# A change to a kernel

A Trainium2 kernel in raw Bass for eight cores. Each change is traced through the code before it is run; then its result is given, and at the end why.

## The inputs

The reference program's inputs, by name, type and shape, before any split over the cores:

~~~text
L0_attn_x: float32 [1, 8192, 2048]
L0_attn_Wq: float32 [2048, 2048]
L0_attn_Wk: float32 [512, 2048]
L0_attn_Wv: float32 [512, 2048]
L0_attn_Wo: float32 [2048, 2048]
L0_ffn_W_router: float32 [2048, 8]
L0_ffn_W_gate: float32 [2048, 5504]
L0_ffn_W_up: float32 [2048, 5504]
L0_ffn_W_down: float32 [5504, 2048]
L0_ffn_sA_gate: float32 [2048, 8]
L0_ffn_sB_gate: float32 [8, 5504]
L0_ffn_sA_up: float32 [2048, 8]
L0_ffn_sB_up: float32 [8, 5504]
L0_ffn_sA_down: float32 [5504, 8]
L0_ffn_sB_down: float32 [8, 2048]
L0_ffn_A_gate: float32 [8, 2048, 8]
L0_ffn_B_gate: float32 [8, 8, 5504]
L0_ffn_A_up: float32 [8, 2048, 8]
L0_ffn_B_up: float32 [8, 8, 5504]
L0_ffn_A_down: float32 [8, 5504, 8]
L0_ffn_B_down: float32 [8, 8, 2048]
L0_ffn_expert_bias: float32 [8]
~~~

## The kernel

This version passes the check below. Parts that the changes do not touch are left out, as marked.

~~~python
# ... lines 1 to 3 stand in the diff
import concourse.bass as bass
import concourse.mybir as mybir
from concourse.bass_utils import run_bass_kernel_spmd
F32 = mybir.dt.float32
BF16 = mybir.dt.bfloat16
AF = mybir.ActivationFunctionType
ALU = mybir.AluOpType
AX = mybir.AxisListType
BF = ml_dtypes.bfloat16
D = 2048
NT = 8192
NCORE = 8
TPC = NT // NCORE
NMY = TPC // 128
NALL = NT // 128
NH = 16
NKV = 4
HD = 128
KV = 512
DFF = 5504
NDFF = DFF // 128
NCB = D // 128
# ... lines 26 to 29 left out
C_EPS_LN = 0
C_EPS_RMS = 1
C_QBIAS = 2
C_VNEPS = 4
RMS_EPS = float(np.finfo(np.float32).eps)
class Tally:
    def __init__(self):
        self.n = 0
    def up(self):
        self.n += 1
        return 1
def build():
    nc = bass.Bass("TRN2", target_bir_lowering=False, dynamic_dma_scratch_size=8192)
    x_my = nc.dram_tensor("x_my", [NT, D], F32, kind="ExternalInput").ap()
    wq_r = nc.dram_tensor("wq_r", [NH, 128, D], F32, kind="ExternalInput").ap()
    wk_r = nc.dram_tensor("wk_r", [NKV, 128, D], F32, kind="ExternalInput").ap()
    wvT = nc.dram_tensor("wvT", [D, KV], F32, kind="ExternalInput").ap()
    woT = nc.dram_tensor("woT", [D, D], F32, kind="ExternalInput").ap()
    wg_r = nc.dram_tensor("wg_r", [NDFF, 128, D], F32, kind="ExternalInput").ap()
    wu_r = nc.dram_tensor("wu_r", [NDFF, 128, D], F32, kind="ExternalInput").ap()
    wd = nc.dram_tensor("wd", [DFF, D], F32, kind="ExternalInput").ap()
    rup = nc.dram_tensor("rup", [D, 152], F32, kind="ExternalInput").ap()
    vbg = nc.dram_tensor("vbg", [72, DFF], F32, kind="ExternalInput").ap()
    vbu = nc.dram_tensor("vbu", [72, DFF], F32, kind="ExternalInput").ap()
    udn = nc.dram_tensor("udn", [DFF, 72], F32, kind="ExternalInput").ap()
# ... lines 55 to 62 stand in the diff
    dnd = [nc.dram_tensor(f"dnd{i}", [4, 512], F32, kind="Internal").ap() for i in range(2)]
    rdd = [nc.dram_tensor(f"rdd{i}", [1, 512], F32, kind="Internal").ap() for i in range(2)]
    ctx = ExitStack()
    def ps(st, name, shape, dt):
        return st.enter_context(nc.psum_tensor(name, shape, dt))
    def sem(name):
        return ctx.enter_context(nc.semaphore(name))
    def at(off, name, shape, dt):
        return nc.alloc_sbuf_tensor_at(name, shape, dt, offset=off)
    CONST0 = 8320
    R0 = CONST0 + 1792
# ... lines 74 to 76 left out
    eye_sb = at(CONST0, "eye_sb", [128, 128], BF16)
    ones_sb = at(CONST0 + 288, "ones_sb", [128, 128], BF16)
    consts_sb = at(CONST0 + 1056, "consts_sb", [128, 8], F32)
    lnA = [at(CONST0 + 1120 + 32 * i, f"lnA{i}", [128, 8], F32) for i in range(4)]
    rv4 = [at(CONST0 + 1248 + 32 * i, f"rv4_{i}", [128, 4], F32) for i in range(2)]
    nshift = at(CONST0 + 1344, "nshift", [128, 8], F32)
    bst1 = at(CONST0 + 1376, "bst1", [128, 24], F32)
    bst2 = at(CONST0 + 1472, "bst2", [128, 24], F32)
    ln1 = [at(CONST0 + 1568 + 32 * i, f"ln1_{i}", [128, 8], F32) for i in range(2)]
    ln2 = [at(CONST0 + 1632 + 32 * i, f"ln2_{i}", [128, 8], F32) for i in range(2)]
    ln3 = [at(CONST0 + 1696 + 32 * i, f"ln3_{i}", [128, 8], F32) for i in range(2)]
    ebias_sb = at(CONST0 + 1760, "ebias_sb", [128, 8], F32)
    wv_sb = at(R0, "wv_sb", [128, NCB * KV], BF16)
# ... lines 90 to 99 stand in the diff
    xown = lambda cb: KVp[:, cb // 4, 2048 + (cb % 4) * TPC: 2048 + (cb % 4 + 1) * TPC]
    wqb = lambda h: KVp[:, h, 6144:8192] if h < 4 else KVp[:, 4 + (h - 4) // 3, 2048 * ((h - 4) % 3 + 1):2048 * ((h - 4) % 3 + 2)]
    vnh = lambda t: KVp[:, t, 1024:1536]
    vnT_own = KVp[:, :, 1536:2048]
    YT_sb = at(R0, "YT_sb", [128, NH * TPC], BF16)
    qth = [at(R0 + 32768 + 2048 * i, f"qth{i}", [128, TPC], BF16) for i in range(2)]
    vnT_sb = at(R0 + 36864, "vnT_sb", [128, NKV * TPC], BF16)
    P_sb = [at(R0 + 45056 + 3072 * i, f"P_sb{i}", [128, 1536], BF16) for i in range(8)]
    pacc_sb = at(R0 + 69632, "pacc_sb", [128, 1536], F32)
    phl_sb = at(R0 + 75776, "phl_sb", [128, 1024], BF16)
# ... lines 110 to 147 left out
    tp_ps = [ps(aC, f"tp_ps{i}", [128, 1024], BF16) for i in range(2)]
    kq_ps = [ps(aC, f"kq_ps{i}", [128, 512], F32) for i in range(3)]
    ssq_ps = ps(aC, "ssq_ps", [128, 512], F32)
    vnT_ps = ssq_ps[:, 0:256].bitcast(BF16)
    v_ps = [ps(aC, f"v_ps{i}", [128, KV], F32) for i in range(2)]
# ... lines 153 to 166 left out
    gu0 = [ps(d1P, f"gu0_{i}", [128, 512], F32) for i in range(2)]
    gps, ups = [gu0[0], gu1[0]], [gu0[1], gu1[1]]
    t2_ps = ps(d1P, "t2_ps", [72, TPC], F32)
    d1P.close()
# ... lines 171 to 182 stand in the diff
    vn_stored = sem("vn_stored")
    q_stored = [sem(f"q_stored{i}") for i in range(2)]
    qth_in = [sem("qth_in0"), sem("qth_in1")]
    vn_in = sem("vn_in")
    s_done, e_done, dn_done = sem("s_done"), sem("e_done"), sem("dn_done")
    pv_done, y_done, yraw_done = sem("pv_done"), sem("y_done"), sem("yraw_done")
    pacc_done, phl_done, dnc_done, yv_done = sem("pacc_done"), sem("phl_done"), sem("dnc_done"), sem("yv_done")
    dnd_out, dred_in, rc_done, rdd_out, rdn_in = sem("dnd_out"), sem("dred_in"), sem("rc_done"), sem("rdd_out"), sem("rdn_in")
    dot_done, dot_read, corr_done = sem("dot_done"), sem("dot_read"), sem("corr_done")
    xr_in = [sem("xr_in0"), sem("xr_in1")]
    wo_in, wo_done = sem("wo_in"), sem("wo_done")
    c_var, c_rstd, x2c_done, x2_stored = sem("c_var"), sem("c_rstd"), sem("x2c_done"), sem("x2_stored")
    c2_var, c2_neg = sem("c2_var"), sem("c2_neg")
    xn2_done, x2tp_done, xn2T_done = sem("xn2_done"), sem("x2tp_done"), sem("xn2T_done")
    rup_in, lora_in = sem("rup_in"), sem("lora_in")
    r_mm, lex_done, tgu_done = sem("r_mm"), sem("lex_done"), sem("tgu_done")
    tgT_mm, tgT_done = sem("tgT_mm"), sem("tgT_done")
    wgu_in = [sem(f"wgu_in{i}") for i in range(4)]
    gu_done, silu_done, hid_done, t2_done = sem("gu_done"), sem("silu_done"), sem("hid_done"), sem("t2_done")
    t2s_done = sem("t2s_done")
    wd_in = [sem(f"wd_in{i}") for i in range(13)]
    dch_done, q_done, ffn_done, fst_done = sem("dch_done"), sem("q_done"), sem("ffn_done"), sem("fst_done")
    x2_in = [sem(f"x2_in{i}") for i in range(3)]
    d_var, d_neg, d_rstd, out_done, out_stored = sem("d_var"), sem("d_neg"), sem("d_rstd"), sem("out_done"), sem("out_stored")
    dve_seq = sem("dve_seq")
    act_seq = sem("act_seq")
    SEQ = [(n, nh) for nh in range(2) for n in range(3)] + [(n, nh) for n in range(3, NDFF) for nh in range(2)]
    LAST = {n: max(s for s, k in enumerate(SEQ) if k[0] == n) for n in range(NDFF)}
    NS = len(SEQ)
    NB = NALL // 4
    JOBS = [("k", b, j) for b in range(4) for j in range(NKV)] + [("q", hf, h) for h in range(NH) for hf in range(2)] \
        + [("k", b, j) for b in range(4, NB) for j in range(NKV)]
    JOB = {k: i for i, k in enumerate(JOBS)}
# ... lines 216 to 228 stand in the diff
    tiles = lambda X: range(3 * X, min(3 * X + 3, NKT))
    DVE_X, ROUNDS, DOTS = [], {}, {}
    LAST_X = [(NALL * u + NALL - 1) // 3 for u in range(NU)]
    for u in range(NU):
        xa_ = (NALL * u + 2) // 3
        inside = list(range(xa_, (NALL * u + NALL) // 3))
        DVE_X.append([inside[i] for i in (3, 4, 6, 7, 9, 10, 12, 13, 15, 16)])
# ... lines 236 to 243 left out
    assert sorted(T for u, ks, a, z in ROUNDS.values() for T in ks) == \
        [T for T in range(NKT) if T // 3 not in DVE_X[T // NALL]]
    ROUND_N = {X: i + 1 for i, X in enumerate(sorted(ROUNDS))}
    UNIT_R = [ROUND_N[LAST_X[u]] for u in range(NU)]
    SUMMED = {T // 3: ROUND_N[X] for X in sorted(ROUNDS) for T in ROUNDS[X][1]}
    ADDED = {X: NADD * u + max(k, 1) for u in range(NU) for k, X in enumerate(DVE_X[u])}
    USED = {X: X + 1 for X in range(NX)}
    Y_N = {u: i + 1 for i, u in enumerate(u for u in range(NU) if u % 3 != 2)}
# ... lines 252 to 270 stand in the diff
        s.wait_ge(xn_done, NALL - 1)
        s.dma_start(out=qth[0][:, :], in_=qtd[:, 0:TPC]).then_inc(qth_in[0], 16)
        s.wait_ge(v_done, NALL)
        s.wait_ge(kq_done, len(JOBS))
        s.dma_start(out=vnT_sb[:, :], in_=vnd).then_inc(vn_in, 16)
        s.dma_start(out=qth[1][:, :], in_=qtd[:, TPC:2 * TPC]).then_inc(qth_in[1], 16)
        for u in range(NU):
# ... lines 278 to 282 left out
            if u == 24:
                for t in range(2):
                    s.dma_start(out=xa2[t][:, :], in_=x_my[t * 128:(t + 1) * 128, :]).then_inc(xr_in[t], 16)
# ... lines 286 to 293 left out
        for t in range(NMY):
# ... lines 295 to 297 left out
            if t + 2 < NMY:
                s.wait_ge(x2_stored, 16 * (t + 1))
                s.wait_ge(xn2_done, 2 * (t + 1))
                s.dma_start(out=xa2[b][:, :], in_=x_my[(t + 2) * 128:(t + 3) * 128, :]).then_inc(xr_in[b], 16)
# ... lines 302 to 311 left out
            if q + 3 < NMY:
                s.wait_ge(out_stored, 32 * (q + 1))
                s.dma_start(out=x2r[q % 3][:, :], in_=out[(q + 3) * 128:(q + 4) * 128, :]).then_inc(x2_in[q % 3], 16)
        s.wait_ge(out_stored, 32 * NMY)
# ... lines 316 to 325 stand in the diff
                        in_=rows(woT)[:, cq * 4:(cq + 1) * 4, :]).then_inc(wo_in, 16)
        def gate_up(n):
            g.dma_start(out=cat(wg_sb[n % 4][:, :], NCB), in_=rows(wg_r[n])).then_inc(wgu_in[n % 4], 16)
            g.dma_start(out=cat(wu_sb[n % 4][:, :], NCB), in_=rows(wu_r[n])).then_inc(wgu_in[n % 4], 16)
        def down(n):
            j, ch = divmod(n, NCH)
            f0 = ch * 4
            nd = min(4, NDFF - f0)
            g.dma_start(out=cat(wdq_sb[n % 13][:, 0:nd * 512], nd),
# ... lines 335 to 338 left out
        g.dma_start(out=cat(rup_sb[:, :], NCB), in_=rows(rup)).then_inc(rup_in, 16)
        g.dma_start(out=vbg_sb[:, :], in_=vbg).then_inc(lora_in, 16)
        g.dma_start(out=vbu_sb[:, :], in_=vbu).then_inc(lora_in, 16)
        g.dma_start(out=cat(udn_sb[:, :], NDFF), in_=rows(udn)).then_inc(lora_in, 16)
# ... lines 343 to 357 left out
            down(n)
    def vector(v):
        dv = Tally()
        def x_stats(t):
# ... lines 362 to 368 stand in the diff
            v.bn_aggr(st[:, 0:2], bst1[:, :]).then_inc(a_var, 1)
            v.wait_ge(a_var, t + 1)
            v.tensor_scalar(st[:, 4:5], st[:, 0:1], -1.0, None, ALU.mult).then_inc(a_neg, 1)
# ... lines 372 to 389 stand in the diff
            if kind == "k":
                if b == 3:
                    v.wait_ge(vn_stored, 16)
                dst = KVh[:, j, b * 512:(b + 1) * 512]
            else:
                k = i - Q0
                if k >= 2:
                    v.wait_ge(q_stored[k % 2], 16 * (k // 2))
                dst = qst[k % 2][:, :]
            v.tensor_tensor(dst, kq_ps[i % 3][:, :], rr_sb[:, :], ALU.mult).then_inc(ssq_free, 1)
        def vn_scale(t):
            v.wait_ge(vsq_done, t + 1)
            v.tensor_reduce(rv4[t % 2][:, :], cat(qst[t % 2][:, :], NKV), AX.X, ALU.add).then_inc(vred_done, 1)
            v.wait_ge(rv_done, t + 1)
            r = rv4[t % 2][:, :].rearrange("p (h o) -> p h o", o=1).broadcast_to([128, NKV, 128])
            v.tensor_tensor(cat(vnh(t), NKV), cat(v_ps[t % 2][:, :], NKV), r, ALU.mult).then_inc(vnh_done, 1)
        def vnT_out(t):
# ... lines 407 to 413 stand in the diff
        x_stats(2)
# ... lines 415 to 449 stand in the diff
            return vnT_sb[:, (h // NKV) * TPC + qb * 512: (h // NKV) * TPC + (qb + 1) * 512]
        def unit_end(u):
            if u % 3 == 2:
                v.wait_ge(pv_done, USED[LAST_X[u]])
# ... lines 454 to 465 left out
            v.tensor_tensor(yraw_sb[:, :], yraw_sb[:, :], dv_sb[:, :], ALU.subtract).then_inc(dve_seq, dv.up())
        def inverse(u):
            v.wait_ge(dred_in, 16 * (u + 1))
            v.tensor_reduce(rc_sb[:, 0:4], dred_sb[:, :].rearrange("p (r c) -> p c r", r=4), AX.X, ALU.add).then_inc(dve_seq, dv.up())
            v.wait_ge(dve_seq, dv.n)
            v.reciprocal(rc_sb[:, 4:8], rc_sb[:, 0:4]).then_inc(rc_done, 1)
        def divide(u):
            h, qb = divmod(u, 2)
            v.wait_ge(rdn_in, 16 * (u + 1))
            v.wait_ge(dve_seq, dv.n)
            v.tensor_tensor(YT_sb[:, h * TPC + qb * 512: h * TPC + (qb + 1) * 512], yraw_sb[:, :], rdn_sb[:, :],
                            ALU.mult).then_inc(corr_done, 1)
        for u in range(NU):
# ... lines 479 to 495 left out
            for k in range(1, 3):
                v.tensor_tensor(pacc_sb[:, 0:512], pacc_sb[:, 0:512], pacc_sb[:, k * 512:(k + 1) * 512], ALU.add).then_inc(dve_seq, dv.up())
                v.wait_ge(dve_seq, dv.n)
            v.tensor_copy(phl_sb[:, 0:512], pacc_sb[:, 0:512]).then_inc(dve_seq, dv.up())
            v.wait_ge(dve_seq, dv.n)
            v.tensor_tensor(phl_sb[:, 512:1024], pacc_sb[:, 0:512], phl_sb[:, 0:512], ALU.subtract).then_inc(phl_done, 1)
        unit_end(NU - 1)
        inverse(NU - 1)
        divide(NU - 1)
        def router(t):
# ... lines 506 to 511 stand in the diff
            v.reciprocal(r_sc[b][:, :], r_sc[b][:, :]).then_inc(dve_seq, dv.up())
            v.wait_ge(dve_seq, dv.n)
            v.tensor_tensor(r_bi[b][:, :], r_sc[b][:, :], ebias_sb[:, :], ALU.add).then_inc(dve_seq, dv.up())
            v.wait_ge(dve_seq, dv.n)
            v.max(r_mx[b][:, :], r_bi[b][:, :]).then_inc(dve_seq, dv.up())
            v.wait_ge(dve_seq, dv.n)
            v.scalar_tensor_tensor(r_bi[b][:, :], r_bi[b][:, :], r_mx[b][:, 1:2], r_sc[b][:, :],
                                   ALU.is_ge, ALU.mult).then_inc(dve_seq, dv.up())
            v.wait_ge(dve_seq, dv.n)
            v.tensor_reduce(r_sum[b][:, 0:1], r_bi[b][:, :], AX.X, ALU.add).then_inc(dve_seq, dv.up())
            v.wait_ge(dve_seq, dv.n)
            v.tensor_scalar(r_sum[b][:, 1:2], r_sum[b][:, 0:1], 1e-8, None, ALU.add).then_inc(dve_seq, dv.up())
            v.wait_ge(dve_seq, dv.n)
            v.reciprocal(r_sum[b][:, 2:3], r_sum[b][:, 1:2]).then_inc(dve_seq, dv.up())
            v.wait_ge(dve_seq, dv.n)
            v.tensor_scalar(r_w9[b][:, 1:9], r_bi[b][:, :], r_sum[b][:, 2:3], 0.125, ALU.mult, ALU.mult).then_inc(dve_seq, dv.up())
            v.wait_ge(dve_seq, dv.n)
# ... lines 529 to 536 left out
        for t in range(NMY):
            b = t % 2
            for oc in range(4):
                v.wait_ge(wo_done, 4 * t + oc + 1)
                v.bn_stats(bst1[:, 6 * oc:6 * oc + 6], cps[(4 * t + oc) % 6][:, :]).then_inc(dve_seq, dv.up())
                if oc == 0 and t >= 2:
                    router(t - 2)
            v.wait_ge(dve_seq, dv.n)
# ... lines 545 to 550 left out
            def stats(oc):
                v.wait_ge(x2c_done, 4 * t + oc + 1)
                v.bn_stats(bst2[:, 6 * oc:6 * oc + 6], xa2[b][:, oc * 512:(oc + 1) * 512]).then_inc(dve_seq, dv.up())
# ... lines 554 to 561 left out
            v.wait_ge(dve_seq, dv.n)
# ... lines 563 to 577 left out
        for j in range(NQ):
            for q in range(NMY):
                b = q % 2
                v.wait_ge(ffn_done, j * NMY + q + 1)
                v.bn_stats(bst3[:, q * 24 + 6 * j:q * 24 + 6 * j + 6],
                           ffn_sb[:, q * D + j * 512: q * D + (j + 1) * 512]).then_inc(fst_done, 1)
                if j == NQ - 1:
# ... lines 585 to 590 left out
                    for hf in range(2):
                        x2 = x2r[q % 3][:, hf * 1024:(hf + 1) * 1024]
                        v.tensor_scalar(x2, x2, 1.0, ln3[b][:, 5:6], ALU.mult, ALU.add).then_inc(dve_seq, dv.up())
                        v.wait_ge(dve_seq, dv.n)
                        v.scalar_tensor_tensor(x2, ffn_sb[:, q * D + hf * 1024: q * D + (hf + 1) * 1024], ln3[b][:, 3:4],
                                               x2, ALU.mult, ALU.add).then_inc(out_done, 1)
    def scalar(a):
        ac = Tally()
        def rstd(dst, src, tmp, scale, eps):
            a.activation(tmp, src, AF.Ln, scale=scale, bias=eps).then_inc(act_seq, ac.up())
            a.wait_ge(act_seq, ac.n)
            return a.activation(dst, tmp, AF.Exp, scale=-0.5)
        ln_eps = consts_sb[:, C_EPS_LN:C_EPS_LN + 1]
        rms_eps = consts_sb[:, C_EPS_RMS:C_EPS_RMS + 1]
        def x_norm(t):
            if t >= NALL:
                return
            st = lnA[t % 4]
            a.wait_ge(a_var, t + 1)
            rstd(st[:, 3:4], st[:, 1:2], st[:, 2:3], 1.0, ln_eps).then_inc(act_seq, ac.up())
            a.wait_ge(a_neg, t + 1)
# ... lines 612 to 619 stand in the diff
            if t < NMY:
                a.activation(qst[t % 2][:, :], v_ps[t % 2][:, :], AF.Square).then_inc(vsq_done, 1)
            elif t < NMY + 4:
# ... lines 623 to 629 stand in the diff
        def square(i):
            a.wait_ge(kq_done, i + 1)
            if i >= 2:
                a.wait_ge(ssq_done, i - 1)
            a.activation(sq_sb[i % 2][:, :], kq_ps[i % 3][:, :], AF.Square).then_inc(sq_done, 1)
        def root(i):
            a.wait_ge(ssq_done, i + 1)
            a.activation(ssq_ps[:, :], ssq_ps[:, :], AF.Ln, scale=1.0 / HD, bias=rms_eps).then_inc(act_seq, ac.up())
            a.wait_ge(act_seq, ac.n)
            if JOBS[i][0] == "q":
# ... lines 640 to 687 stand in the diff
                if X - 8 in ADDED:
                    a.wait_ge(pacc_done, ADDED[X - 8])
                    a.wait_ge(pv_done, USED[X - 8])
                else:
                    a.wait_ge(dn_done, SUMMED[X - 8])
            n = 512 * len(tiles(X))
            a.activation(P_sb[X % 8][:, 0:n], S_ps[X % 2][:, 0:n], AF.Exp).then_inc(e_done, 1)
        def router_exp(t):
# ... lines 696 to 698 left out
            a.activation(r_ex[t % 2][:, :], rps[:, 0:8], AF.Exp, scale=-1.0).then_inc(lex_done, 1)
        def factors_out(t):
            a.wait_ge(tgT_mm, t + 1)
            a.activation(cat(tgu_sb[:, :], 3)[:, :, t * 128:(t + 1) * 128], cat(tgT_ps, 3), AF.Copy).then_inc(tgT_done, 1)
        def xn2T_out(t, r):
            a.wait_ge(x2tp_done, 2 * t + r + 1)
            a.activation(cat(xn2T[:, :], NCB)[:, r * 8:(r + 1) * 8, t * 128:(t + 1) * 128], cat(ctp[:, :], 8),
                         AF.Copy).then_inc(xn2T_done, 1)
        for t in range(NMY):
# ... lines 708 to 718 left out
            rstd(ln2[b][:, 3:4], ln2[b][:, 1:2], ln2[b][:, 2:3], 1.0, ln_eps).then_inc(act_seq, ac.up())
            a.wait_ge(c2_neg, t + 1)
            a.wait_ge(act_seq, ac.n)
            a.activation(ln2[b][:, 5:6], ln2[b][:, 4:5], AF.Copy, scale=ln2[b][:, 3:4]).then_inc(act_seq, ac.up())
# ... lines 723 to 725 left out
            for hf in range(2):
                a.activation(xn2b[:, hf * 1024:(hf + 1) * 1024], xa2[b][:, hf * 1024:(hf + 1) * 1024], AF.Identity,
                             scale=ln2[b][:, 3:4], bias=ln2[b][:, 5:6]).then_inc(xn2_done, 1)
# ... lines 729 to 744 left out
        for j in range(NQ):
            for q in range(NMY):
                a.wait_ge(q_done, j * NMY + q + 1)
                a.activation(ffn_sb[:, q * D + j * 512: q * D + (j + 1) * 512], ops[q][:, :], AF.Copy).then_inc(ffn_done, 1)
                if j == NQ - 1:
# ... lines 750 to 753 left out
                    rstd(ln3[b][:, 3:4], ln3[b][:, 1:2], ln3[b][:, 2:3], 1.0, ln_eps).then_inc(act_seq, ac.up())
                    a.wait_ge(d_neg, q + 1)
                    a.wait_ge(act_seq, ac.n)
                    a.activation(ln3[b][:, 5:6], ln3[b][:, 4:5], AF.Identity, scale=ln3[b][:, 3:4],
                                 bias=nshift[:, q:q + 1]).then_inc(d_rstd, 1)
    def tensor(te):
        def x_transposes(t):
            if t >= NALL:
# ... lines 762 to 769 stand in the diff
                mm.then_inc(xtr_done, 1)
        def v_mm(t):
            if t >= 2:
# ... lines 773 to 787 stand in the diff
            te.wait_ge(vnh_done, t + 1)
            if FREED["vn", t] >= 2:
                te.wait_ge(ssq_free, FREED["vn", t] - 1)
            for j in range(NKV):
                mm = te.transpose(vnT_ps[:, j * 128:(j + 1) * 128], vnh(t)[:, j * 128:(j + 1) * 128], eye_sb[:, :])
            mm.then_inc(vnt_done, 1)
        def job(i):
# ... lines 795 to 831 stand in the diff
            x_transposes(t + 3)
# ... lines 833 to 852 stand in the diff
                    continue
                kt = T % NALL
                if kt == 0 and u >= 1:
                    te.wait_ge(yraw_done, u)
                if T == 0:
                    te.wait_ge(vev_done, NALL)
                mm = te.matmul(yT_ps[:, :], KVh[:, u // (2 * NKV), NT + kt * 128:NT + (kt + 1) * 128],
                               P_sb[X % 8][:, (T % 3) * 512:(T % 3 + 1) * 512], start=(kt == 0), stop=(kt == NALL - 1))
                if kt == NALL - 1 and T != 3 * X + 2:
                    mm.then_inc(y_done, 1)
            return mm
        def row_sums(X):
# ... lines 865 to 872 left out
            for i, T in enumerate(ks):
                k = (i + 2) % 4 if last else i % 4
                mm = te.matmul(dn_ps[32 * k:32 * k + 32, :], ones_sb[:, 0:32],
                               P_sb[T // 3 % 8][:, (T % 3) * 512:(T % 3 + 1) * 512],
                               start=(first and i < 4), stop=(last and i >= len(ks) - 4), tile_position=(0, 32 * k))
            mm.then_inc(dn_done, 1)
        def dots(u):
            te.wait_ge(yv_done, u + 1)
            te.wait_ge(dnc_done, u + 1)
            te.matmul(dn_ps[:, :], ones_sb[:, :], yv_sb[:, :], start=True, stop=True).then_inc(dot_done, 1)
        late = None
# ... lines 884 to 890 stand in the diff
                if i >= 2:
                    te.wait_ge(e_done, i - 1)
                for T in tiles(i):
                    u, kt = divmod(T, NALL)
                    h, qb = divmod(u, 2)
                    if qb == 0 and kt == 0:
                        te.wait_ge(qth_in[h % 2], 16 * (h // 2 + 1))
                    mm = te.matmul(S_ps[i % 2][:, (T % 3) * 512:(T % 3 + 1) * 512], KVh[:, h // NKV, kt * 128:(kt + 1) * 128],
                                   qth[h % 2][:, qb * 512:(qb + 1) * 512], start=True, stop=True)
                mm.then_inc(s_done, 1)
            if i < 2:
                continue
            X = i - 2
            te.wait_ge(e_done, X + 1)
            if late is not None:
                values(late, late * 3 // NALL + 1).then_inc(pv_done, 1)
                late = None
            u = X * 3 // NALL
            mm = values(X, u)
            if X == LAST_X[u] and X < NX - 1 and (3 * X + 2) // NALL != u:
                late = X
            elif X < NX - 1:
                mm.then_inc(pv_done, 1)
# ... lines 914 to 917 left out
        def x2_transposes(t, r):
# ... lines 919 to 923 left out
            for j in range(8):
                c = r * 8 + j
                mm = te.transpose(ctp[:, j * 128:(j + 1) * 128], xn2b[:, c * 128:(c + 1) * 128], eye_sb[:, :])
            mm.then_inc(x2tp_done, 1)
        def router_mm(t):
# ... lines 929 to 932 left out
            for cb in range(NCB):
                mm = te.matmul(rps[:, :], xn2T[:, cb * TPC + t * 128: cb * TPC + (t + 1) * 128],
                               rup_sb[:, cb * 152:(cb + 1) * 152], start=(cb == 0), stop=(cb == NCB - 1))
            mm.then_inc(r_mm, 1)
        def factors_T(t):
# ... lines 938 to 940 left out
            for k in range(3):
                mm = te.transpose(tgT_ps[:, k * 128:(k + 1) * 128], tgu[t % 2][:, k * 72:(k + 1) * 72], eye_sb[:, :])
            mm.then_inc(tgT_mm, 1)
        te.wait_ge(corr_done, NU - 1)
        te.wait_ge(wo_in, 64)
        for t in range(NMY):
            for oc in range(4):
# ... lines 948 to 954 left out
                for cb in range(NCB):
                    mm = te.matmul(cps[f % 6][:, :], YT_sb[:, cb * TPC + t * 128: cb * TPC + (t + 1) * 128],
                                   wo_sb[:, cb * D + oc * 512: cb * D + (oc + 1) * 512],
                                   start=(cb == 0), stop=(cb == NCB - 1))
                mm.then_inc(wo_done, 1)
# ... lines 960 to 1006 left out
        def down_mm(n, q):
            ch = n % NCH
            for dd in range(min(4, NDFF - ch * 4)):
                f = ch * 4 + dd
                mm = te.matmul(ops[q][:, :], hid[:, f * TPC + q * 128: f * TPC + (q + 1) * 128],
# ... lines 1012 to 1016 left out
        for j in range(NQ - 1):
            for ch in range(NCH):
                n = j * NCH + ch
                te.wait_ge(wd_in[n % 13], 16 * (n // 13 + 1))
                for q in range(NMY):
# ... lines 1022 to 1027 left out
                    mm = down_mm(n, q)
                    if ch == NCH - 1:
                        down_lora(j, q)
                mm.then_inc(dch_done, 1)
# ... lines 1032 to 1047 left out
def prep_inputs(I):
# ... lines 1049 to 1051 left out
    wq_r = blocks(np.asarray(I["L0_attn_Wq"], f32).T, NH)
    wk_r = blocks(np.asarray(I["L0_attn_Wk"], f32).T, NKV)
# ... lines 1054 to 1060 left out
    ug = np.concatenate([np.asarray(I["L0_ffn_sA_gate"], f32),
                         np.asarray(I["L0_ffn_A_gate"], f32).transpose(1, 0, 2).reshape(D, 64)], axis=1)
    uu = np.concatenate([np.asarray(I["L0_ffn_sA_up"], f32),
                         np.asarray(I["L0_ffn_A_up"], f32).transpose(1, 0, 2).reshape(D, 64)], axis=1)
    rup = np.ascontiguousarray(np.concatenate([np.asarray(I["L0_ffn_W_router"], f32), ug, uu], axis=1))
    vbg = np.concatenate([np.asarray(I["L0_ffn_sB_gate"], f32),
                          np.asarray(I["L0_ffn_B_gate"], f32).reshape(64, DFF)], axis=0)
    vbu = np.concatenate([np.asarray(I["L0_ffn_sB_up"], f32),
                          np.asarray(I["L0_ffn_B_up"], f32).reshape(64, DFF)], axis=0)
    udn = np.concatenate([np.asarray(I["L0_ffn_sA_down"], f32),
                          np.asarray(I["L0_ffn_A_down"], f32).transpose(1, 0, 2).reshape(DFF, 64)], axis=1)
# ... lines 1072 to 1086 stand in the diff
        m = dict(common)
        m["x_my"] = np.ascontiguousarray(np.concatenate([x[c * TPC:, :], x[:c * TPC, :]], axis=0))
        in_maps.append(m)
    return in_maps
def kernel(**inputs):
# ... lines 1092 to 1094 left out
    out = np.concatenate([np.asarray(r["out"]) for r in res.results], axis=0)
    return out.reshape(1, NT, D).astype(np.float32)
~~~

## The check

Each version is built for the chip and then run in the instruction-level simulator with its race detector on. The run must end, and the outputs must be finite and agree with the reference within bounds. A version can fail by a data race, a semaphore race, a deadlock, NaN or inf, wrong values, a read of memory that it has not written, or a refusal by the build. The simulator fills memory that was never written with NaN and refuses most reads of bytes that still belong to an earlier tile.

## Change 1, to the kernel above

~~~diff
--- before.py
+++ after.py
@@ -1,3 +1,4 @@
+import math
 import numpy as np
 import ml_dtypes
 from contextlib import ExitStack
@@ -55,8 +56,6 @@
     vbd = nc.dram_tensor("vbd", [72, D], F32, kind="ExternalInput").ap()
     ebias = nc.dram_tensor("ebias", [128, 8], F32, kind="ExternalInput").ap()
     eye = nc.dram_tensor("eye", [128, 128], BF16, kind="ExternalInput").ap()
-    ones = nc.dram_tensor("ones", [128, 128], BF16, kind="ExternalInput").ap()
-    consts = nc.dram_tensor("consts", [128, 8], F32, kind="ExternalInput").ap()
     out = nc.dram_tensor("out", [TPC, D], F32, kind="ExternalOutput").ap()
     qtd = nc.dram_tensor("qtd", [128, NH * TPC], BF16, kind="Internal").ap()
     vnd = nc.dram_tensor("vnd", [128, NKV * TPC], BF16, kind="Internal").ap()
@@ -90,10 +89,17 @@
     wk_sb = at(R0 + 16384, "wk_sb", [128, NKV * D], BF16)
     xa = [at(R0 + 32768 + 8192 * i, f"xa{i}", [128, D], F32) for i in range(2)]
     xn = [at(R0 + 49152 + 4096 * i, f"xn{i}", [128, D], BF16) for i in range(2)]
-    xnT_sb = at(R0 + 57344, "xnT_sb", [128, NCB * 512], BF16)
-    sq_sb = [at(R0 + 73728 + 1024 * i, f"sq_sb{i}", [128, 512], BF16) for i in range(2)]
-    qst = [at(R0 + 75776 + 1024 * i, f"qst{i}", [128, 512], BF16) for i in range(2)]
-    rr_sb = at(R0 + 77824, "rr_sb", [128, 512], F32)
+    xnT_sb = at(R0 + 57344, "xnT_sb", [128, 6 * D], BF16)
+    xnTs = xnT_sb[:, :].rearrange("p (s c q) -> p s c q", s=6, c=NCB)
+    place = lambda t: (0, 1, 2, 3, 4, 5, 2, 3)[t % 8]
+    DMA_T = [t for t in range(NMY, NALL) if t % 4 < 3]
+    PE_T = [t for t in range(NALL) if t not in DMA_T]
+    NDT = {t: i + 1 for i, t in enumerate(DMA_T)}
+    NPT = {t: i + 1 for i, t in enumerate(PE_T)}
+    pos = lambda t: t if t < NMY or t % 8 < 4 else t + (2 if t % 4 < 2 else -2)
+    sq_sb = [at(R0 + 81920 + 1024 * i, f"sq_sb{i}", [128, 512], BF16) for i in range(2)]
+    qst = [at(R0 + 83968 + 1024 * i, f"qst{i}", [128, 512], BF16) for i in range(2)]
+    rr_sb = at(R0 + 86016, "rr_sb", [128, 512], F32)
     KV_sb = at(KV0, "KV_sb", [128, NKV * 2 * NT], BF16)
     KVh = KV_sb[:, :].rearrange("p (h w) -> p h w", h=NKV)
     KVp = KV_sb[:, :].rearrange("p (k w) -> p k w", k=2 * NKV)
@@ -171,12 +177,13 @@
     d2P = ExitStack()
     opb = [ps(d2P, f"opb{i}", [128, 512], F32) for i in range(NMY)]
     ops = [opb[i] for i in (6, 7, 2, 3, 0, 1, 4, 5)]
-    consts_in = sem("consts_in")
+    eye_in, ebias_in, consts_set = sem("eye_in"), sem("ebias_in"), sem("consts_set")
     x_in = [sem(f"x_in{i}") for i in range(2)]
-    wv_in, wk_in = [sem(f"wv_in{i}") for i in range(4)], sem("wk_in")
+    wv_in, wk_in = [sem(f"wv_in{i}") for i in range(4)], [sem(f"wk_in{i}") for i in range(NKV)]
     wq_in = [sem(f"wq_in{i}") for i in range(4)]
     a_var, a_neg, xn_done = sem("a_var"), sem("a_neg"), sem("xn_done")
     xtr_done, xnT_done = sem("xtr_done"), sem("xnT_done")
+    xT_in, xg_in = sem("xT_in"), [sem(f"xg_in{i}") for i in range(2)]
     v_done, vev_done = sem("v_done"), sem("vev_done")
     vsq_done, vred_done, rv_done, vnh_done, vnt_done = sem("vsq_done"), sem("vred_done"), sem("rv_done"), sem("vnh_done"), sem("vnt_done")
     kq_done, sq_done, ssq_done, rr_done, ssq_free = sem("kq_done"), sem("sq_done"), sem("ssq_done"), sem("rr_done"), sem("ssq_free")
@@ -216,13 +223,14 @@
     Q0 = JOB["q", 0, 0]
     USES = []
     for b in range(NB):
-        if 1 <= b <= 2:
-            USES.append(("vn", 4 * b - 1))
+        if b >= 1:
+            USES.append(("job", JOB["k", b, 0] - 1))
         if b < 2:
-            USES += [("vn", 4 * b + k) for k in range(3)]
-        USES += [("job", JOB["k", b, j]) for j in range(NKV)]
+            USES += [("vn", 4 * b + k) for k in range(4)]
+        USES += [("job", JOB["k", b, j]) for j in range(NKV - 1)]
         if b == 3:
-            USES += [("job", Q0 + k) for k in range(2 * NH)]
+            USES += [("job", Q0 - 1 + k) for k in range(2 * NH)]
+    USES.append(("job", len(JOBS) - 1))
     FREED = {k: i + 1 for i, k in enumerate(USES)}
     NKT = NU * NALL
     NX = (NKT + 2) // 3
@@ -252,19 +260,36 @@
     cat = lambda ap, c: ap.rearrange("p (c o) -> p c o", c=c)
     rows = lambda ap: ap.rearrange("(c p) o -> p c o", p=128)
     def sync(s):
-        for t in range(NALL):
-            if t == 14:
-                s.wait_ge(ssq_free, FREED["vn", NMY - 1])
-                s.dma_start(out=cat(vnd, 2 * NKV), in_=vnT_own).then_inc(vn_stored, 16)
-            if t == 21:
+        def x_turn(t):
+            if t >= NALL:
+                return
+            s.wait_ge(xn_done, t + 1)
+            if t >= NMY + 4:
+                s.wait_ge(kq_done, JOB["k", t // 4 - (1 if t % 4 >= 2 else 2), NKV - 1] + 1)
+            s.dma_start_transpose(out=xnTs[:, place(t), :, :], in_=xn[t % 2][:, :]).then_inc(xT_in, 16)
+        for t in range(10):
+            if t >= 2:
+                s.wait_ge(xn_done, t - 1)
+            if t == 2:
+                s.wait_ge(wv_in[2], 16)
+            s.dma_start(out=xa[t % 2][:, :], in_=x_my[t * 128:(t + 1) * 128, :]).then_inc(x_in[t % 2], 16)
+        x_turn(8)
+        x_turn(9)
+        s.wait_ge(ssq_free, FREED["vn", NMY - 1])
+        s.dma_start(out=cat(vnd, 2 * NKV), in_=vnT_own).then_inc(vn_stored, 16)
+        for b in range(2, NB):
+            t = 4 * b
+            if b != 4:
+                x_turn(t + 2)
+            x_turn(t + 4)
+            x_turn(t + 5)
+            if b == 3:
+                x_turn(t + 6)
                 for k in range(2 * NH):
                     h, hf = divmod(k, 2)
                     s.wait_ge(ssq_free, FREED["job", Q0 + k])
                     s.dma_start(out=qtd[:, h * TPC + hf * 512: h * TPC + (hf + 1) * 512],
                                 in_=qst[k % 2][:, :]).then_inc(q_stored[k % 2], 16)
-            if t >= 2:
-                s.wait_ge(xn_done, t - 1)
-            s.dma_start(out=xa[t % 2][:, :], in_=x_my[t * 128:(t + 1) * 128, :]).then_inc(x_in[t % 2], 16)
         for k in range(2):
             s.wait_ge(q_stored[k], 16 * NH)
         s.wait_ge(vn_stored, 16)
@@ -316,10 +341,17 @@
     def gpsimd(g):
         for c in range(4):
             g.dma_start(out=cat(wv_sb[:, c * 4 * KV:(c + 1) * 4 * KV], 4), in_=rows(wvT)[:, 4 * c:4 * c + 4, :]).then_inc(wv_in[c], 16)
+        g.wait_ge(x_in[0], 32)
         for j in range(NKV):
-            g.dma_start(out=wk_sb[:, j * D:(j + 1) * D], in_=wk_r[j]).then_inc(wk_in, 16)
-        for h in range(NH):
-            g.dma_start(out=wqb(h), in_=wq_r[h]).then_inc(wq_in[h // 4], 16)
+            g.dma_start(out=wk_sb[:, j * D:(j + 1) * D], in_=wk_r[j]).then_inc(wk_in[j], 16)
+        for t in range(5, NALL):
+            if t >= 10:
+                g.wait_ge(xn_done, t - 1)
+                g.dma_start(out=xa[t % 2][:, :], in_=x_my[t * 128:(t + 1) * 128, :]).then_inc(xg_in[t % 2], 16)
+            h = t - 5
+            if h < NH:
+                g.wait_ge(xn_done, min(t - 1, 17))
+                g.dma_start(out=wqb(h), in_=wq_r[h]).then_inc(wq_in[h // 4], 16)
         g.wait_ge(dn_done, UNIT_R[15])
         for cq in range(4):
             g.dma_start(out=cat(wo_sb[:, cq * 4 * D:(cq + 1) * 4 * D], 4),
@@ -362,7 +394,10 @@
             if t >= NALL:
                 return
             st = lnA[t % 4]
-            v.wait_ge(x_in[t % 2], 16 * (t // 2 + 1))
+            if t < 10:
+                v.wait_ge(x_in[t % 2], 16 * (t // 2 + 1))
+            else:
+                v.wait_ge(xg_in[t % 2], 16 * ((t - 10) // 2 + 1))
             for k in range(4):
                 v.bn_stats(bst1[:, 6 * k:6 * k + 6], xa[t % 2][:, k * 512:(k + 1) * 512]).then_inc(dve_seq, dv.up())
             v.wait_ge(dve_seq, dv.n)
@@ -372,18 +407,15 @@
         def xT_out(t):
             if t >= NALL:
                 return
-            b, k = divmod(t, 4)
             for r in range(2):
-                v.wait_ge(xtr_done, 2 * t + r + 1)
-                if t < NMY:
-                    v.tensor_copy(KVp[:, 2 * r:2 * r + 2, 2048:6144].rearrange("p k (c q) -> p k c q", c=4)[:, :, :, t * 128:(t + 1) * 128],
-                                  tp_ps[r][:, :].rearrange("p (k c q) -> p k c q", k=2, c=4)).then_inc(xnT_done, 1)
+                v.wait_ge(xtr_done, 2 * (NPT[t] - 1) + r + 1)
+                if t >= NMY:
+                    if t >= NMY + 4:
+                        v.wait_ge(kq_done, JOB["k", t // 4 - 1, NKV - 1] + 1)
+                    v.tensor_copy(xnTs[:, place(t), 8 * r:8 * r + 8, :], cat(tp_ps[r][:, :], 8)).then_inc(xnT_done, 1)
                     continue
-                if t >= NMY + 4:
-                    v.wait_ge(v_done, t - 3)
-                    v.wait_ge(kq_done, JOB["k", b - 1, NKV - 1] + 1)
-                v.tensor_copy(cat(xnT_sb[:, :], NCB)[:, 8 * r:8 * r + 8, k * 128:(k + 1) * 128],
-                              cat(tp_ps[r][:, :], 8)).then_inc(xnT_done, 1)
+                v.tensor_copy(KVp[:, 2 * r:2 * r + 2, 2048:6144].rearrange("p k (c q) -> p k c q", c=4)[:, :, :, t * 128:(t + 1) * 128],
+                              tp_ps[r][:, :].rearrange("p (k c q) -> p k c q", k=2, c=4)).then_inc(xnT_done, 1)
         def scale(i):
             kind, b, j = JOBS[i]
             v.wait_ge(rr_done, i + 1)
@@ -407,7 +439,13 @@
             v.wait_ge(vnt_done, t + 1)
             dst = KVp[:, :, 1536:2048].rearrange("p (j b) q -> p j b q", b=2)[:, :, t // 4, (t % 4) * 128:(t % 4 + 1) * 128]
             v.tensor_copy(dst, cat(vnT_ps, NKV)).then_inc(ssq_free, 1)
-        v.wait_ge(consts_in, 64)
+        v.memset(consts_sb[:, :], 0.0).then_inc(dve_seq, dv.up())
+        v.wait_ge(dve_seq, dv.n)
+        v.memset(consts_sb[:, C_EPS_LN:C_EPS_LN + 1], 1e-5)
+        v.memset(consts_sb[:, C_EPS_RMS:C_EPS_RMS + 1], RMS_EPS)
+        v.memset(consts_sb[:, C_QBIAS:C_QBIAS + 1], -0.5 * math.log(128.0))
+        v.memset(consts_sb[:, C_VNEPS:C_VNEPS + 1], 1e-24)
+        v.memset(ones_sb[:, :], 1.0).then_inc(consts_set, 1)
         x_stats(0)
         x_stats(1)
         xT_out(0)
@@ -415,35 +453,47 @@
         x_stats(3)
         for b in range(NB):
             t = 4 * b
-            xT_out(t + 1)
-            if b >= 1:
-                scale(JOB["k", b, 0] - 1)
-            if 1 <= b <= 2:
-                vn_scale(t - 1)
-            x_stats(t + 4)
-            xT_out(t + 2)
+            i = JOB["k", b, 0]
             if b < 2:
+                xT_out(t + 1)
+                if b == 1:
+                    scale(i - 1)
+                xT_out(t + 2)
                 vn_scale(t)
-            if 1 <= b <= 2:
-                vnT_out(t - 1)
-            xT_out(t + 3)
-            x_stats(t + 5)
-            if b < 2:
+                if b == 1:
+                    x_stats(8)
+                xT_out(t + 3)
                 vn_scale(t + 1)
                 vnT_out(t)
                 vn_scale(t + 2)
                 vnT_out(t + 1)
-            x_stats(t + 6)
-            if b < 2:
+                x_stats(4 if b == 0 else 9)
+                vn_scale(t + 3)
                 vnT_out(t + 2)
-            scale(JOB["k", b, 0])
-            x_stats(t + 7)
-            scale(JOB["k", b, 1])
-            xT_out(t + 4)
-            scale(JOB["k", b, 2])
+                if b == 0:
+                    x_stats(5)
+                vnT_out(t + 3)
+                scale(i)
+                if b == 0:
+                    xT_out(4)
+                else:
+                    x_stats(10)
+                scale(i + 1)
+                x_stats(6 if b == 0 else 11)
+                scale(i + 2)
+                x_stats(7 if b == 0 else 12)
+                continue
+            scale(i - 1)
+            xT_out(t + 3)
+            for k in range(5, 8):
+                x_stats(t + k)
+            scale(i)
+            scale(i + 1)
+            scale(i + 2)
+            x_stats(t + 8)
             if b == 3:
                 for k in range(2 * NH):
-                    scale(Q0 + k - 1)
+                    scale(Q0 - 1 + k)
         scale(len(JOBS) - 1)
         def vn_of(u):
             h, qb = divmod(u, 2)
@@ -506,6 +556,8 @@
             b = t % 2
             if t < 2:
                 v.memset(r_w9[b][:, 0:1], 0.125)
+            if t == 0:
+                v.wait_ge(ebias_in, 16)
             v.wait_ge(lex_done, t + 1)
             v.tensor_scalar(r_sc[b][:, :], r_ex[b][:, :], 1.0, None, ALU.add).then_inc(dve_seq, dv.up())
             v.wait_ge(dve_seq, dv.n)
@@ -612,8 +664,10 @@
             a.wait_ge(act_seq, ac.n)
             a.activation(st[:, 5:6], st[:, 4:5], AF.Copy, scale=st[:, 3:4]).then_inc(act_seq, ac.up())
             a.wait_ge(act_seq, ac.n)
-            if t >= 2:
-                a.wait_ge(xtr_done, 2 * (t - 1))
+            if t >= 2 and t - 2 in NPT:
+                a.wait_ge(xtr_done, 2 * NPT[t - 2])
+            elif t >= 2:
+                a.wait_ge(xT_in, 16 * NDT[t - 2])
             a.activation(xn[t % 2][:, :], xa[t % 2][:, :], AF.Identity, scale=st[:, 3:4], bias=st[:, 5:6]).then_inc(xn_done, 1)
         def v_out(t):
             a.wait_ge(v_done, t + 1)
@@ -623,7 +677,7 @@
                 a.wait_ge(vnt_done, NMY)
             elif t < NMY + 8:
                 a.wait_ge(vn_stored, 16)
-            a.activation(KVh[:, :, NT + t * 128:NT + (t + 1) * 128], cat(v_ps[t % 2][:, :], NKV), AF.Copy).then_inc(vev_done, 1)
+            a.activation(KVh[:, :, NT + pos(t) * 128:NT + (pos(t) + 1) * 128], cat(v_ps[t % 2][:, :], NKV), AF.Copy).then_inc(vev_done, 1)
         def v_norm(t):
             a.wait_ge(vred_done, t + 1)
             rstd(rv4[t % 2][:, :], rv4[t % 2][:, :], rv4[t % 2][:, :], 1.0, consts_sb[:, C_VNEPS:C_VNEPS + 1]).then_inc(rv_done, 1)
@@ -640,48 +694,64 @@
                 a.activation(rr_sb[:, :], ssq_ps[:, :], AF.Exp, scale=-0.5, bias=consts_sb[:, C_QBIAS:C_QBIAS + 1]).then_inc(rr_done, 1)
             else:
                 a.activation(rr_sb[:, :], ssq_ps[:, :], AF.Exp, scale=-0.5).then_inc(rr_done, 1)
-        a.dma_start(out=consts_sb[:, :], in_=consts).then_inc(consts_in, 16)
-        a.dma_start(out=eye_sb[:, :], in_=eye).then_inc(consts_in, 16)
-        a.dma_start(out=ones_sb[:, :], in_=ones).then_inc(consts_in, 16)
-        a.dma_start(out=ebias_sb[:, :], in_=ebias).then_inc(consts_in, 16)
-        a.wait_ge(consts_in, 64)
-        x_norm(0)
-        x_norm(1)
-        x_norm(2)
+        a.dma_start(out=eye_sb[:, :], in_=eye).then_inc(eye_in, 16)
+        a.dma_start(out=ebias_sb[:, :], in_=ebias).then_inc(ebias_in, 16)
+        a.wait_ge(consts_set, 1)
+        a.activation(nshift[:, 0:1], consts_sb[:, C_EPS_LN:C_EPS_LN + 1], AF.Exp)
+        for t in range(3):
+            x_norm(t)
         for b in range(NB):
             t = 4 * b
-            x_norm(t + 3)
-            if 1 <= b <= 2:
-                v_norm(t - 1)
+            i = JOB["k", b, 0]
+            if b < 2:
+                x_norm(3 if b == 0 else 7)
+                v_out(t)
+                if b == 1:
+                    root(i - 1)
+                v_norm(t)
+                if b == 1:
+                    x_norm(8)
+                v_out(t + 1)
+                v_norm(t + 1)
+                v_out(t + 2)
+                v_norm(t + 2)
+                x_norm(4 if b == 0 else 9)
+                v_out(t + 3)
+                v_norm(t + 3)
+                if b == 0:
+                    x_norm(5)
+                square(i)
+                square(i + 1)
+                root(i)
+                if b == 1:
+                    x_norm(10)
+                square(i + 2)
+                root(i + 1)
+                x_norm(6 if b == 0 else 11)
+                square(i + 3)
+                root(i + 2)
+                continue
+            root(i - 1)
             v_out(t)
-            if b == 4:
-                root(JOB["k", b, 0] - 1)
+            v_out(t + 1)
             x_norm(t + 4)
-            if b < 2:
-                v_norm(t)
-            v_out(t + 1)
+            v_out(t + 2)
             x_norm(t + 5)
-            if b < 2:
-                v_norm(t + 1)
-            v_out(t + 2)
-            i = JOB["k", b, 0]
+            v_out(t + 3)
             square(i)
-            if b < 2:
-                v_norm(t + 2)
+            x_norm(t + 6)
             square(i + 1)
             root(i)
-            x_norm(t + 6)
+            x_norm(t + 7)
             square(i + 2)
             root(i + 1)
             square(i + 3)
             root(i + 2)
-            v_out(t + 3)
-            root(i + 3)
             if b == 3:
-                square(Q0)
-                for k in range(1, 2 * NH):
+                for k in range(2 * NH):
                     square(Q0 + k)
-                    root(Q0 + k - 1)
+                    root(Q0 - 1 + k)
+        root(len(JOBS) - 1)
         for X in range(NX):
             a.wait_ge(s_done, X + 1)
             if X >= 8:
@@ -762,8 +832,8 @@
                 return
             te.wait_ge(xn_done, t + 1)
             for r in range(2):
-                if t >= 1:
-                    te.wait_ge(xnT_done, 2 * (t - 1) + r + 1)
+                if NPT[t] >= 2:
+                    te.wait_ge(xnT_done, 2 * (NPT[t] - 2) + r + 1)
                 for j in range(8):
                     c = r * 8 + j
                     mm = te.transpose(tp_ps[r][:, j * 128:(j + 1) * 128], xn[t % 2][:, c * 128:(c + 1) * 128], eye_sb[:, :])
@@ -773,15 +843,17 @@
                 te.wait_ge(vev_done, t - 1)
             if 2 <= t < NMY + 2:
                 te.wait_ge(vnh_done, t - 1)
+            if t in NDT:
+                te.wait_ge(xT_in, 16 * NDT[t])
             for cb in range(NCB):
-                if cb % 8 == 0:
-                    te.wait_ge(xnT_done, 2 * t + cb // 8 + 1)
+                if t in NPT and cb % 8 == 0:
+                    te.wait_ge(xnT_done, 2 * (NPT[t] - 1) + cb // 8 + 1)
                 if t == 0 and cb % 4 == 0:
                     te.wait_ge(wv_in[cb // 4], 16)
                 if t < NMY:
                     lhs = xown(cb)[:, t * 128:(t + 1) * 128]
                 else:
-                    lhs = xnT_sb[:, cb * 512 + (t % 4) * 128: cb * 512 + (t % 4 + 1) * 128]
+                    lhs = xnTs[:, place(t), cb, :]
                 mm = te.matmul(v_ps[t % 2][:, :], lhs, wv_sb[:, cb * KV:(cb + 1) * KV], start=(cb == 0), stop=(cb == NCB - 1))
             mm.then_inc(v_done, 1)
         def vn_transposes(t):
@@ -795,37 +867,38 @@
             kind, b, j = JOBS[i]
             if i >= 3:
                 te.wait_ge(ssq_free, FREED["job", i - 3])
-            if i == 0:
-                te.wait_ge(wk_in, 64)
+            if i < NKV:
+                te.wait_ge(wk_in[i], 16)
             if kind == "q" and b == 0 and j % 4 == 0:
                 te.wait_ge(wq_in[j // 4], 64)
-            if kind == "k":
+            if kind == "k" and b < 2:
                 te.wait_ge(xnT_done, 8 * (b + 1))
             for cb in range(NCB):
                 if kind == "q":
                     w, x = wqb(j)[:, cb * 128:(cb + 1) * 128], xown(cb)[:, b * 512:(b + 1) * 512]
                 else:
                     w = wk_sb[:, j * D + cb * 128: j * D + (cb + 1) * 128]
-                    x = xown(cb)[:, b * 512:(b + 1) * 512] if b < 2 else xnT_sb[:, cb * 512:(cb + 1) * 512]
-                mm = te.matmul(kq_ps[i % 3][:, :], w, x, start=(cb == 0), stop=(cb == NCB - 1))
+                    x = xown(cb)[:, b * 512:(b + 1) * 512] if b < 2 else xnTs[:, 2 * (b % 2):2 * (b % 2) + 4, cb, :]
+                out_ = kq_ps[i % 3][:, :] if kind == "q" or b < 2 else cat(kq_ps[i % 3][:, :], 4)
+                mm = te.matmul(out_, w, x, start=(cb == 0), stop=(cb == NCB - 1))
             mm.then_inc(kq_done, 1)
         def squares_sum(i):
             te.wait_ge(sq_done, i + 1)
             if FREED["job", i] >= 2:
                 te.wait_ge(ssq_free, FREED["job", i] - 1)
             te.matmul(ssq_ps[:, :], ones_sb[:, :], sq_sb[i % 2][:, :], start=True, stop=True).then_inc(ssq_done, 1)
-        te.wait_ge(consts_in, 64)
+        te.wait_ge(eye_in, 16)
         x_transposes(0)
         for b in range(NB):
             t = 4 * b
             i = JOB["k", b, 0]
-            x_transposes(t + 1)
+            if b < 2:
+                x_transposes(t + 1)
             v_mm(t)
-            if b == 4:
+            if b >= 1:
                 squares_sum(i - 1)
-            if 1 <= b <= 2:
-                vn_transposes(t - 1)
-            x_transposes(t + 2)
+            if b < 2:
+                x_transposes(t + 2)
             v_mm(t + 1)
             if b < 2:
                 vn_transposes(t)
@@ -833,20 +906,25 @@
             v_mm(t + 2)
             if b < 2:
                 vn_transposes(t + 1)
+            v_mm(t + 3)
+            if b < 2:
+                vn_transposes(t + 2)
             job(i)
             if b < 2:
-                vn_transposes(t + 2)
-            x_transposes(t + 4)
-            for k in range(1, NKV):
-                job(i + k)
-                squares_sum(i + k - 1)
-            v_mm(t + 3)
-            squares_sum(i + NKV - 1)
+                vn_transposes(t + 3)
+            job(i + 1)
+            squares_sum(i)
+            if b == 0:
+                x_transposes(4)
+            job(i + 2)
+            squares_sum(i + 1)
+            job(i + 3)
+            squares_sum(i + 2)
             if b == 3:
-                job(Q0)
-                for k in range(1, 2 * NH):
+                for k in range(2 * NH):
                     job(Q0 + k)
-                    squares_sum(Q0 + k - 1)
+                    squares_sum(Q0 - 1 + k)
+        squares_sum(len(JOBS) - 1)
         def values(X, u):
             for T in tiles(X):
                 if T // NALL != u:
@@ -884,7 +962,7 @@
         for i in range(NX + 2):
             if i < NX:
                 if i == 0:
-                    te.wait_ge(xnT_done, 2 * NALL)
+                    te.wait_ge(xnT_done, 2 * len(PE_T))
                     te.wait_ge(ssq_free, len(USES) - 2)
                 if i == 1:
                     te.wait_ge(ssq_free, len(USES))
@@ -1072,15 +1150,10 @@
     vbd = np.concatenate([np.asarray(I["L0_ffn_sB_down"], f32),
                           np.asarray(I["L0_ffn_B_down"], f32).reshape(64, D)], axis=0)
     ebias = np.ascontiguousarray(np.broadcast_to(np.asarray(I["L0_ffn_expert_bias"], f32).reshape(1, 8), (128, 8)))
-    consts = np.zeros((128, 8), f32)
-    consts[:, C_EPS_LN] = 1e-5
-    consts[:, C_EPS_RMS] = RMS_EPS
-    consts[:, C_QBIAS] = -0.5 * np.log(128.0)
-    consts[:, C_VNEPS] = 1e-24
     common = dict(
         wq_r=wq_r, wk_r=wk_r, wvT=wvT, woT=woT, wg_r=wg_r, wu_r=wu_r, wd=wd,
         rup=rup, vbg=vbg, vbu=vbu, udn=udn, vbd=vbd, ebias=ebias,
-        eye=np.eye(128, dtype=BF), ones=np.ones((128, 128), BF), consts=consts,
+        eye=np.eye(128, dtype=BF),
     )
     in_maps = []
     for c in range(NCORE):
~~~

### Trace

1. Hunks in order.
- `import math`; DRAM `ones` and `consts` removed, also on the host.
- `xnT_sb` grows to 6 slots (24576 bytes); `place`, `pos`, `DMA_T`, `PE_T`, `NDT`, `NPT` added; `sq_sb`, `qst`, `rr_sb` move up 8192 bytes.
- Semaphores: `eye_in`, `ebias_in`, `consts_set`, `wk_in[0..3]`, `xT_in`, `xg_in[0..1]`.
- `USES` reordered, hence `FREED`.
- `sync`: `x_turn` with `dma_start_transpose` onto `xT_in`; loads of tiles 0..9; stores of `vnd`, `qtd` moved.
- `gpsimd`: loads of tiles 10..63 onto `xg_in`; `wk`, `wq` loads gated.
- `vector`: `x_stats` wait split, `xT_out` rewritten, memsets of `consts_sb` and `ones_sb`, loop reordered, `ebias_in` wait.
- `scalar`: `x_norm` waits on `xtr_done` or `xT_in`, `v_out` uses `pos`, warm-up Exp into `nshift`, loop reordered.
- `tensor`: `NPT`/`NDT` counts, `xnTs` operands, 3-D `out_`, loop reordered, `xnT_done` target `2 * len(PE_T)`.

2. Tables. `DMA_T` = 8, 9, 10, 12, 13, 14, 16, ..., 62 (42 tiles), so `NDT[8]=1`, `NDT[9]=2`, `NDT[10]=3`, `NDT[12]=4`. `PE_T` = 0..7, 11, 15, ..., 63 (22 tiles), final `xnT_done` 44. Sync issues `x_turn` for 8, 9, then b=2: 10, 12, 13; b=3: 14, 16, 17, 18; b=4: 20, 21; b=15: 62 only. That issue order equals `DMA_T`, so the counts name the right tiles if completions come one at a time.

3. Do they come one at a time? All 42 transposes increment the single semaphore: `s.dma_start_transpose(...).then_inc(xT_in, 16)`. `x_turn(8)` waits `xn_done >= 9` and issues. `x_turn(9)` waits `s.wait_ge(xn_done, t + 1)`, which is 10. The `kq_done` wait is skipped because 9 < `NMY + 4`. Sync never waits on `xT_in`.

4. Does `xn_done >= 10` imply that transpose 8 has landed? The tenth increment comes from `x_norm(9)`. There `t - 2 = 7` is in `NPT`, so it waits `xtr_done >= 16` and not `xT_in`. On the scalar queue it follows `v_out(6)` and `v_norm(6)`, which depend on `v_done`, `vred_done` and tiles below 8. It also needs `x_stats(9)`, which waits `x_in[1] >= 80`, the load of tile 9. That load is issued before `x_turn(8)`. No link of the chain passes through `xT_in`, so transposes 8 and 9 can be in flight together.

5. Who waits on the first count? In block b=1 the scalar engine runs `x_norm(10)`: `t - 2 = 8` is not in `NPT`, so `a.wait_ge(xT_in, 16 * NDT[8])`, value 16, before it overwrites `xn[0]`. The tensor engine's `v_mm(8)` runs `te.wait_ge(xT_in, 16 * NDT[t])`, also 16, before reading `xnTs[:, 0, cb, :]`. The Trainium skill, "DMA: Bandwidth & Descriptors", states that completion is not first-in-first-out per issuing engine. It also states that with two DMAs in flight on one semaphore, the later one's early increments can fill the earlier one's count. The value 16 can therefore be made up of increments from transpose 9 while transpose 8 is unfinished. This is a wait that different increments can meet, and the missing order is structural: no schedule supplies it.

6. A middle trip. `x_turn(12)` waits `xn_done >= 13`; `x_norm(12)` waited `xT_in >= 48`, covering 8, 9, 10 when counted whole. `x_turn(13)` waits `xn_done >= 14` and `kq_done >= JOB["k",1,3]+1 = 8`; `x_norm(13)` has `t - 2 = 11` in `NPT` and waits `xtr_done >= 18` only. Transposes 12 and 13 overlap, and `v_mm(12)` and `x_norm(14)` wait for 64. Likewise `x_norm(14)` covers only 12, so 13 and 14 overlap at the value 80. The fault repeats in each block.

7. Earlier events: the constants. The zero memset is fenced by `dve_seq` before the four column memsets. Those four carry no increment; only `v.memset(ones_sb[:, :], 1.0).then_inc(consts_set, 1)` does, and the scalar engine waits on it before reading `consts_sb`. The Trainium skill, "PSUM — Partial Sum Buffer", calls the VectorE queue strict FIFO, and engine-attached increments fire on completion. Whether the detector accepts the last increment as covering the earlier four is not shown, so a data-race report here is possible but not established. The tensor engine first reads `ones_sb` in `squares_sum(0)` after `sq_done >= 1`, which the scalar engine raises after its `consts_set` wait, so that read is ordered.

8. Space. `R0` = 8320 + 1792 = 10112. `xnT_sb` covers R0+57344 to R0+81920, meeting `sq_sb[0]` exactly. `rr_sb` now ends at R0+86016+2048 = R0+88064, against R0+79872 before. `KV0` is set in lines left out, so overlap with `KV_sb` cannot be decided here.

9. `USES` against the vector order. b=0: vn0..3, jobs 0..2. b=1: job 3, vn4..7, jobs 4..6. The vector loop issues `vnT_out(0..3)`, `scale(0..2)`, then `scale(3)`, `vnT_out(4..7)`, `scale(4..6)`. At b=3 it issues jobs 11, 12..14, then 15..46; `JOB["k",4,0] - 1 = 47` opens b=4. The tensor order of `squares_sum` and `vn_transposes` matches, so `FREED` is consistent.

10. Deadlock in the opening. Sync's load of tile 2 waits `xn_done >= 1` and `wv_in[2] >= 16`, both available. GpSimd waits `x_in[0] >= 32` and then loads `wk`. `x_in[0]` loads are separated by `xn_done`, which follows `x_stats` of the previous tile, so each has one DMA in flight. The same holds for `xg_in`: tile 12 waits `xn_done >= 11`, after `x_stats(10)` saw 16. In b=1, vector `x_stats(8)` needs `xn_done >= 7`, raised in scalar b=0 by `x_norm(6)`. `x_norm(9)` needs `x_stats(9)`, placed after `vnT_out(5)`, which needs `v_norm(6)` via `vn_scale(6)`; scalar issues that first. No cycle stands before step 5's waits are reached.

11. Slots and positions. Block 3 (tiles 12..15) uses places 4, 5, 2, 3 and reads slots 2..5, giving key order 14, 15, 12, 13. `pos` gives 12→14, 13→15, 14→12, 15→13, which agrees. `x_turn(14)` into slot 2 waits `kq_done >= JOB["k",2,3]+1 = 12`, the last reader of tile 10 there. `x_turn(16)` into slot 0 also waits 12. The transpose is bf16, issued from SP into SBUF at a 32-byte multiple, with 128 partitions, as the hardware constraints require. How the builder maps a [128, 2048] source onto a 3-D destination is not printed; a refusal or another layout remains possible.

12. Weighing. The shared `xT_in` with transposes 8 and 9 unordered is present on every schedule, and the waits for 16 in `x_norm(10)` and `v_mm(8)` meet it in block 1. A build refusal of the transpose shape, an overlap with `KV_sb`, or a report on the memsets would come earlier, but none follows from the printed lines. The stale read of `xnTs` slot 0 and the overwrite of `xn[0]` are consequences of the ambiguous wait. The forecast is a semaphore race on `xT_in`.

Verdict before the run: it fails with a semaphore race (chance of passing: 7 in 100).

### Result

The version failed with a semaphore race.

~~~text
SemaphoreRace: Activation (I-4706) waits for semaphore $122 xT_in >= 16, which can be met by SP (I-171) (incremented it to 16) and also by SP (I-173) (incremented it to 32): on hardware the wait may pass after either.
~~~

## Trying a fix

Steps 3 to 5 found it: Activation's `xT_in` >= 16 is `x_norm(10)`'s wait; SP's I-171 and I-173 are transposes 8 and 9. Later blocks repeat it (step 6). The semaphore needs splitting by tile parity, because `x_norm(t)` orders each `xn` buffer's successive transposes.

~~~diff
--- before.py
+++ after.py
@@ -95,5 +95,5 @@
     DMA_T = [t for t in range(NMY, NALL) if t % 4 < 3]
     PE_T = [t for t in range(NALL) if t not in DMA_T]
-    NDT = {t: i + 1 for i, t in enumerate(DMA_T)}
+    NDT = {t: len([w for w in DMA_T if w <= t and w % 2 == t % 2]) for t in DMA_T}
     NPT = {t: i + 1 for i, t in enumerate(PE_T)}
     pos = lambda t: t if t < NMY or t % 8 < 4 else t + (2 if t % 4 < 2 else -2)
@@ -184,5 +184,5 @@
     a_var, a_neg, xn_done = sem("a_var"), sem("a_neg"), sem("xn_done")
     xtr_done, xnT_done = sem("xtr_done"), sem("xnT_done")
-    xT_in, xg_in = sem("xT_in"), [sem(f"xg_in{i}") for i in range(2)]
+    xT_in, xg_in = [sem(f"xT_in{i}") for i in range(2)], [sem(f"xg_in{i}") for i in range(2)]
     v_done, vev_done = sem("v_done"), sem("vev_done")
     vsq_done, vred_done, rv_done, vnh_done, vnt_done = sem("vsq_done"), sem("vred_done"), sem("rv_done"), sem("vnh_done"), sem("vnt_done")
@@ -267,5 +267,5 @@
             if t >= NMY + 4:
                 s.wait_ge(kq_done, JOB["k", t // 4 - (1 if t % 4 >= 2 else 2), NKV - 1] + 1)
-            s.dma_start_transpose(out=xnTs[:, place(t), :, :], in_=xn[t % 2][:, :]).then_inc(xT_in, 16)
+            s.dma_start_transpose(out=xnTs[:, place(t), :, :], in_=xn[t % 2][:, :]).then_inc(xT_in[t % 2], 16)
         for t in range(10):
             if t >= 2:
@@ -668,5 +668,5 @@
                 a.wait_ge(xtr_done, 2 * NPT[t - 2])
             elif t >= 2:
-                a.wait_ge(xT_in, 16 * NDT[t - 2])
+                a.wait_ge(xT_in[t % 2], 16 * NDT[t - 2])
             a.activation(xn[t % 2][:, :], xa[t % 2][:, :], AF.Identity, scale=st[:, 3:4], bias=st[:, 5:6]).then_inc(xn_done, 1)
         def v_out(t):
@@ -845,5 +845,5 @@
                 te.wait_ge(vnh_done, t - 1)
             if t in NDT:
-                te.wait_ge(xT_in, 16 * NDT[t])
+                te.wait_ge(xT_in[t % 2], 16 * NDT[t])
             for cb in range(NCB):
                 if t in NPT and cb % 8 == 0:
~~~

Transpose 12 needs `xn_done` >= 13, after `x_norm(12)` waited for transpose 10. Transpose 13 follows `x_norm(11)`, which waited for 9. So each semaphore gains a count only after its previous one is complete, and the waits become unambiguous. `NDT` must now count per parity: 8, 10, 12 give 1, 2, 3 and 9, 13 give 1, 2. One more semaphore is used. The remaining risks are the constant memsets and buffer overlaps in left-out lines. A pass is likely. Chance of passing: 82 in 100.

The patched version passed the check.

The run confirms the split by tile parity; the patched version was not run on a chip. It cures the fault and adds no order between transposes of different parity. Tiles 8 and 9, or 12 and 13, may still be in flight together, so that overlap is kept. The five edits passed together, so none is proven alone. The forecast's risks, the memsets and the buffers in left-out lines, raised no report. No other printed place needs the same mend.

## Why change 1 failed

The rule comes from the Trainium skill, "DMA: Bandwidth & Descriptors": DMAs in flight together need separate semaphores where a wait names the count of one of them, and only the full increment of 16 shows that the data has landed. A wait for the total of all of them, such as the one for 64 on `wq_in`, may share a semaphore. Before the change no DMA fed this path: the TensorEngine transposed every tile, and its instructions raise `xtr_done` in program order. By that skill page a chip is exposed too (not run): `xn[0]` can be overwritten, or slot 0 read, before transpose 8 finishes.

The trace in hindsight. Steps 3 to 5 decided it and hold. The overlaps in step 6 (12 with 13 at 64, 13 with 14 at 80) recount correctly; the patched version puts each of these pairs on two semaphores. Step 12 misplaces one wait: `x_norm(10)` stands in block 1, but `v_mm(8)` stands in block 2, where `t` is 8. The forecast does not rest on that.

Step 8 rested on `KV0` in left-out lines, and step 11 on the builder's unprinted handling of the 3-D transpose destination. The patched version differs from the failing one only in `NDT` and `xT_in`, so it keeps the four memsets without increments of step 7, the layout of step 8 and the transpose of step 11. The build and the simulator accepted all three; on the chip they are not run.

To carry over. When a change counts a stream of DMAs on one semaphore, check each count that some wait names. Every later DMA on that semaphore must be ordered after that wait, or after the full increments of all the DMAs that the wait counts. If one is ordered after neither, its increments can meet the wait while an earlier DMA is unfinished.
